# A change to a kernel

A Trainium2 kernel in raw Bass. Each change is traced through the code before it is run; then its result is given, and at the end why.

## The inputs

From the reference program:

~~~python
kernel_name = 'mk_vit_tower_d2_tok_img4096_r4_d197e6'
~~~

The reference program's inputs, by name, type and shape:

~~~text
x: float32 [32, 64, 64, 2]
L0_tok_A_abslog: float32 [64, 64]
L0_tok_A_phase: float32 [64, 64]
L0_attn_Wq: float32 [1024, 1024]
L0_attn_Wk: float32 [1024, 1024]
L0_attn_Wv: float32 [1024, 1024]
L0_attn_Wo: float32 [1024, 1024]
L0_ffn_w_idx: int32 [1024, 1024]
L0_ffn_absmax: float32 [16384]
L0_ffn_bias: float32 [1024]
L1_attn_W_in: float32 [4096, 1024]
L1_attn_conv_w: float32 [2048, 4]
L1_attn_conv_b: float32 [2048]
L1_attn_Wx: float32 [96, 2048]
L1_attn_dt_ln_w: float32 [64]
L1_attn_b_ln_w: float32 [16]
L1_attn_c_ln_w: float32 [16]
L1_attn_Wdt: float32 [2048, 64]
L1_attn_dt_bias: float32 [2048]
L1_attn_A: float32 [2048, 16]
L1_attn_D_param: float32 [2048]
L1_attn_W_out: float32 [1024, 2048]
L1_ffn_W_base: float32 [1024, 1024]
L1_ffn_b_base: float32 [1024]
L1_ffn_W_router: float32 [8, 1024]
L1_ffn_A: float32 [8, 16, 1024]
L1_ffn_B: float32 [8, 1024, 16]
~~~

## The kernel

This version passes the check below. Parts that the changes do not touch are left out, as marked.

~~~python
from contextlib import ExitStack
import numpy as np
import concourse.bass as bass
from concourse import mybir
F32 = mybir.dt.float32
F32R = mybir.dt.float32r
BF16 = mybir.dt.bfloat16
I32 = mybir.dt.int32
ALU = mybir.AluOpType
ACT = mybir.ActivationFunctionType
AXX = mybir.AxisListType.X
P = 128
NSEQ, S, E = 32, 64, 1024
NMODE = 64
KC = E // P
# ... lines 16 to 29 left out
QKV0, WO0, FFN0, WIN0, GATE0, WOUT0, LA0, LB0, BASE0, NSTRIP = 0, 24, 32, 40, 56, 72, 88, 89, 90, 98
RAW = 2
# ... lines 32 to 106 left out
HALVES = 2 * KC
FG = 8
EARLY = 7
LATE = [[7], [8], [9], [10], [11], [12], [13, 14], [15]]
BY_ACT = [4 if i < 2 else 3 for i in range(HALVES)]
BY_DVE = [PAIRS - n for n in BY_ACT]
ACT0 = [sum(BY_ACT[:i]) for i in range(HALVES + 1)]
DVE0 = [sum(BY_DVE[:i]) for i in range(HALVES + 1)]
# ... lines 115 to 122 left out
def strip_use(i0, jj, n):
    return i0 // n + jj * (4 // n)
class Own:
    def __init__(self, eng, sem, start=0):
        self.eng, self.sem, self.start, self.n = eng, sem, start, 0
    def link(self, ins):
        self.n += 1
        ins.then_inc(self.sem, 1)
        self.eng.wait_ge(self.sem, self.start + self.n)
def tower(nc, ins, out, nblk=NBLK, stop=9):
    with ExitStack() as ctx:
# ... lines 134 to 151 left out
        with ExitStack() as c:
# ... lines 153 to 156 left out
            mode = sb("mode", [P, 2, S], F32, c)
            dqi = sb("dqi", [P, 2, 2, HALF], I32, c)
            dqf = sb("dqf", [P, 2, 2, HALF], BF16, c)
            sb("up_to_u", [P, (T + KC * T + (RAW + 2 * SPL) * KC * P) - (2 * S * (NSEQ + 32 + 12) + 15 * S + 4 * HALF + 2 * HALF)], F32, c)
# ... lines 161 to 172 left out
            with ExitStack() as c2:
                low = sb("low", [P, 2, FG, 4, 32], F32, c2)
                low_im = sb("low_im", [P, FG, 4, 32], F32, c2)
                high_ = sb("high", [P, 2, 2, FG, NBLK, KC, NB], F32, c2)
# ... lines 177 to 181 left out
        raw = sb("raw", [P, RAW, KC, P])
# ... lines 183 to 246 left out
        s_px = sem("s_px")
# ... lines 248 to 252 left out
        s_dqw = [sem(f"s_dqw{n}") for n in range(2)]
        s_dq = sem("s_dq")
# ... lines 255 to 259 left out
        s_raw = [sem(f"s_raw{n}") for n in range(RAW)]
        s_wh, s_wl, s_strip = sem("s_wh"), sem("s_wl"), sem("s_strip")
# ... lines 262 to 264 left out
        s_mean, s_xc, s_sq, s_squ = sem("s_mean"), sem("s_xc"), sem("s_sq"), sem("s_squ")
        s_r0, s_xh, s_xl = sem("s_r0"), sem("s_xh"), sem("s_xl")
        s_rstd, s_rT, s_gr = sem("s_rstd"), sem("s_rT"), sem("s_gr")
        s_act = sem("s_act")
        s_qk, s_perm, s_rot, s_logit = sem("s_qk"), sem("s_perm"), sem("s_rot"), sem("s_logit")
        s_ein, s_exp, s_prob, s_ptm, s_ptc = sem("s_ein"), sem("s_exp"), sem("s_prob"), sem("s_ptm"), sem("s_ptc")
        s_vT, s_vtm = sem("s_vT"), sem("s_vtm")
        s_v, s_pv, s_ao, s_ah, s_al = sem("s_v"), sem("s_pv"), sem("s_ao"), sem("s_ah"), sem("s_al")
        s_conv, s_u, s_gt = sem("s_conv"), sem("s_u"), sem("s_gt")
        s_gst = [sem(f"s_gst{n}") for n in range(2)]
        s_gin = [sem(f"s_gin{n}") for n in range(2)]
        s_wdt = [sem(f"s_wdt{n}") for n in range(2)]
        s_prm, s_prms, s_prmA, s_xs = sem("s_prm"), sem("s_prms"), sem("s_prmA"), sem("s_xs")
        s_z = sem("s_z")
        s_crow, s_cb = sem("s_crow"), sem("s_cb")
        s_bt, s_dgB = sem("s_bt"), sem("s_dgB")
        s_tr, s_duT, s_ur = sem("s_tr"), sem("s_duT"), sem("s_ur")
        s_hst, s_hld = sem("s_hst"), sem("s_hld")
        s_part, s_fin, s_dlc = sem("s_part"), sem("s_fin"), sem("s_dlc")
        s_settle = sem("s_settle")
        s_own = {n: sem(f"s_own_{n}") for n in ("norm", "soft", "conv", "scale", "prm", "sp", "y", "route")}
        s_dm, s_sp, s_sp1, s_sp2, s_dlt = sem("s_dm"), sem("s_sp"), sem("s_sp1"), sem("s_sp2"), sem("s_dlt")
        s_pd = sem("s_pd")
        s_dA, s_w, s_scan, s_p, s_acc, s_y = sem("s_dA"), sem("s_w"), sem("s_scan"), sem("s_p"), sem("s_acc"), sem("s_y")
        s_dgD = sem("s_dgD")
        s_yc = sem("s_yc")
        s_zr = sem("s_zr")
        s_xhfree = sem("s_xhfree")
        s_ln = sem("s_ln")
        s_yo = sem("s_yo")
        s_yh, s_yl = sem("s_yh"), sem("s_yl")
        s_hs = sem("s_hs")
        s_rout, s_w16, s_wTm, s_wT, s_hw, s_hwh, s_hwl = (sem(n) for n in (
            "s_rout", "s_w16", "s_wTm", "s_wT", "s_hw", "s_hwh", "s_hwl"))
        s_rex = sem("s_rex")
        s_base = sem("s_base")
        s_xfree = sem("s_xfree")
        s_updA, s_meanA, s_xcA = sem("s_updA"), sem("s_meanA"), sem("s_xcA")
        s_sqc, s_var, s_fm, s_fmc, s_lg = sem("s_sqc"), sem("s_var"), sem("s_fm"), sem("s_fmc"), sem("s_lg")
        CR_STRIP, CR_WL, CR_UPD, CR_CONV, CR_U, CR_GT = 1, 2, 4, 4, 2, 4
        CR_DM, CR_DLT, CR_SCAN, CR_Y = 2, 1, 2, 2
        block = ctx.enter_context(nc.Block())
        LNU = 4 * KC
        SCALES = 2 + 2 * KC + 1
        UPDS = 4 * KC
        def strip_done(b, i):
            return b * NSTRIP + i + 1 + CR_STRIP
        def block_in(b, k):
            return u[:, k, :] if b else hT[:, 0, k, :, :].rearrange("p b s -> p (b s)")
        def slot(b, i):
            return (b * NSTRIP + i) % SPL
        def high(b, i):
            return lb[0][:, :, :] if i == LB0 else wh[:, slot(b, i), :, :]
        def rest(b, i):
            return lb[1][:, :, :] if i == LB0 else wl[:, slot(b, i), :, :]
        def settle(eng):
            eng.sem_inc(s_settle, 1)
        def loop(eng, n):
            settle(eng)
            return eng.Fori(0, n)
        def load_codes(eng, i):
            m, q = i // 2, i % 2
            for c in range(2):
                eng.dma_start(dqi[64 * c:64 * c + 64, q, :, :],
                              ins["w_idx"][m].rearrange("(r p) x -> p r x", r=2)[:, :, q * HALF:(q + 1) * HALF]).then_inc(s_dqi[q], 16)
        @block.sync
        def _(sp):
            for r in (0, NMODE):
                sp.dma_start(mode[r:r + NMODE, 0, :], ins["abslog"]).then_inc(s_mode, 16)
                sp.dma_start(mode[r:r + NMODE, 1, :], ins["phase"]).then_inc(s_mode, 16)
            sp.dma_start(cst[:, :], ins["const"]).then_inc(s_mode, 16)
            def load_absmax(i):
                m, q = i // 2, i % 2
                sp.dma_start(dqa[:, q, :], ins["absmax"][m, :, q * HALF:(q + 1) * HALF]).then_inc(s_dqa[q], 16)
            load_codes(sp, 0)
            sp.dma_start(dg[:, :, :].rearrange("p n c -> p (n c)"), ins["dg"]).then_inc(s_diag, 16)
            load_codes(sp, 1)
            for q in range(2):
                load_absmax(q)
            for dst, src in ((wxT[:, :, :], ins["wx"]),
                             (a_sb[:, :], ins["a"]), (wr[:, :, :], ins["wr"]), (conv[:, :, :], ins["conv"]),
                             (bias[:, :, :], ins["bias"]), (lnw[0:PRM, :], ins["lnw"])):
                sp.dma_start(dst, src).then_inc(s_cst, 16)
# ... lines 348 to 354 stand in the diff
                if i >= 2:
                    m, q = (i - 2) // 2, i % 2
                    sp.wait_ge(s_dq, i - 1)
                    sp.dma_start(w_ffn[m, :, q * HALF:(q + 1) * HALF], dqw[:, q, :]).then_inc(s_dqw[q], 16)
                    if i < HALVES:
                        load_absmax(i)
            for q in range(2):
                sp.wait_ge(s_dqw[q], 16 * KC)
            sp.wait_ge(s_hT, S // 2)
            def strips(b, i0, n4, src, s0):
                with loop(sp, n4) as jj:
                    for q in range(4):
                        i = i0 + q
# ... lines 368 to 382 stand in the diff
                                first_strips(0, n, n + 1)
                    strips(b, QKV0 + 4, 5, ins["w"], 4)
                    strips(b, WO0, 2, ins["w"], WO0)
                if stop >= 3:
                    strips(b, FFN0, 2, w_ffn, 0)
                if stop >= 4:
                    strips(b, WIN0, 4, ins["w"], WIN0 - KC)
                    sp.wait_ge(s_upd, b * UPDS + 16 + CR_UPD)
                    settle(sp)
                    sp.dma_start(h0[b], h[:, :, :]).then_inc(s_hst, 16)
                    for q in range(2):
                        sp.dma_start(wdt[:, q, :], ins["wdt"][q]).then_inc(s_wdt[q], 16)
                    strips(b, GATE0, 4, ins["w"], GATE0 - KC)
                    for i in range(WOUT0, WOUT0 + 4):
                        sp.wait_ge(s_wl, b * NSTRIP + i - RAW + 1 + CR_WL)
                        sp.dma_start(raw[:, i % RAW, :, :].rearrange("p k c -> p (k c)"), ins["w"][i - KC]
                                     ).then_inc(s_raw[i % RAW], 16)
                    for m in range(2):
                        sp.wait_ge(s_dm, b * DC + m + 1 + CR_DM)
                        sp.dma_start(wdt[:, m, :], ins["wdt"][m + 2]).then_inc(s_wdt[m], 16)
                    for q in range(2):
                        sp.wait_ge(s_gst[q], b * (16 * (DC // 2)) + 16 * (DC // 2) + 16)
                    settle(sp)
                    for m in range(DC):
                        q = m % 2
                        if m >= 2 and m % 2 == 0:
                            sp.wait_ge(s_y, b * (DC // 2) + m // 2)
                        if m >= 2 and m % 2 == 1:
                            sp.wait_ge(s_yo, b * (DC // 2) + m // 2)
                        settle(sp)
                        sp.dma_start(gin[:, q, :], gates[b, m]).then_inc(s_gin[q], 16)
                        if 2 <= m < DC - 2:
                            sp.wait_ge(s_dm, b * DC + m + 1 + CR_DM)
                            sp.dma_start(wdt[:, q, :], ins["wdt"][m + 2]).then_inc(s_wdt[q], 16)
                    sp.wait_ge(s_p, (b + 1) * (DC * G - TAIL))
                    settle(sp)
                    sp.dma_start(h[:, :, :], h0[b]).then_inc(s_hld, 16)
                    strips(b, WOUT0 + 4, 3, ins["w"], WOUT0 + 4 - KC)
                    if b + 1 < nblk:
                        if b == 0:
                            sp.wait_ge(s_h0, 16)
                            sp.wait_ge(s_keep, 32)
                        sp.wait_ge(s_yl, (b + 1) * DC)
                        sp.dma_start(u[:, 0:KC, :], h0[b + 1]).then_inc(s_h, 16)
                if stop >= 5:
                    for i in range(LA0, NSTRIP):
                        sp.wait_ge(s_wl, b * NSTRIP + i - RAW + 1 + CR_WL)
                        sp.dma_start(raw[:, i % RAW, :, :].rearrange("p k c -> p (k c)"), ins["w"][i - KC]
                                     ).then_inc(s_raw[i % RAW], 16)
                if b + 1 < nblk:
                    first_strips(b + 1)
                done = {1: 0, 2: 8, 3: 16, 4: 24, 5: 32}[min(stop, 5)]
                if stop >= 5 and b == nblk - 1:
                    for m in range(0, KC, 2):
                        sp.wait_ge(s_upd, b * UPDS + 24 + m + 2 + CR_UPD)
                        sp.dma_start(out[b, :, m:m + 2, :], h[:, m:m + 2, :]).then_inc(s_out, 16)
                else:
                    if stop >= 2:
                        sp.wait_ge(s_upd, b * UPDS + done + CR_UPD)
                    else:
                        sp.wait_ge(s_h, 16 * b)
                    sp.dma_start(out[b], h[:, :, :]).then_inc(s_out, 16)
            sp.wait_ge(s_out, (nblk + (3 if stop >= 5 else 0)) * 16 + 16)
        @block.gpsimd
        def _(pool):
            pool.sem_inc(s_out, 16)
            def split(b, i0, jj=0):
                i = b * NSTRIP + jj * 4 + i0
                pool.wait_ge(s_wh, i + 1)
                pool.tensor_tensor(rest(b, i0), raw[:, i0 % RAW, :, :],
                                   high(b, i0).bitcast(F32), ALU.subtract).then_inc(s_wl, 1)
            def splits(b, i0, i1):
                for i in range(i0, i1):
                    split(b, i)
            def split_loop(b, i0, n4):
                with loop(pool, n4) as jj:
                    for q in range(4):
                        split(b, i0 + q, jj)
            pool.sem_inc(s_wl, CR_WL)
            for b in range(nblk):
# ... lines 463 to 488 left out
                if stop >= 5:
                    splits(b, LA0, NSTRIP)
        @block.scalar
        def _(act):
# ... lines 493 to 501 left out
            def masks(i):
                q = i % 2
                if i == 0:
                    converted(0)
                if i + 1 < HALVES:
                    converted(i + 1)
                act.wait_ge(s_dqf, i + 1)
                for j in range(BY_ACT[i]):
                    at = ACT0[i] + j
                    if at >= 2:
                        act.wait_ge(s_mka, at - 1)
                    A(away[:, at % 2, :, :], dqf[:, q, :, :], ACT.Abs, bias=C("minus", BY_DVE[i] + j, 1)).then_inc(s_away, 1)
                    act.wait_ge(s_away, at + 1)
                    if at >= RING_ACT:
                        act.wait_ge(s_useda, at - RING_ACT + 1)
                    A(mka[:, at % RING_ACT, :, :], away[:, at % 2, :, :], ACT.Relu, bias=C("one"), scale=-1.0).then_inc(s_mka, 1)
            def copies(g):
                for n in range(4 * g, 4 * g + 4):
                    act.wait_ge(s_filt, n + 1)
                    A(hT[:, :, :, :, 2 * n:2 * n + 2].rearrange("p b k c e -> p (b k c) e"),
                      psg[:, n % 4, :].rearrange("p (e x) -> p x e", e=2), ACT.Copy).then_inc(s_hT, 1)
            re, im = slice(0, NMODE), slice(NMODE, P)
            turns, size = wrk[:, 0, :, :], wrk[:, 1, :, :]
            turns12, size12 = coef[:, 0, :, 12:24], coef[:, 1, :, 12:24]
            masks(0)
            act.wait_ge(s_tab, TAB_SIN[0])
            for r, cos, sin in ((re, 0, 1), (im, 1, 0)):
                A(tab[r, cos, :, :], size[r, :, :], ACT.Sin, bias=C("half_pi")[r, :], scale=-1.0).then_inc(s_tabA, 1)
                A(tab[r, sin, :, :], turns[r, :, :], ACT.Sin, bias=0.0).then_inc(s_tabA, 1)
            masks(1)
            act.wait_ge(s_tab, TAB_SIN[1])
            A(tabs[:, 0, :, :], size12, ACT.Sin, bias=C("half_pi"), scale=-1.0).then_inc(s_tabA, 1)
            for n, cols in enumerate((slice(0, 4), slice(4, 12))):
                A(tabs[:, 1, :, cols], turns12[:, :, cols], ACT.Sin, bias=0.0, scale=C("turn", n, 1)).then_inc(s_tabA, 1)
            act.wait_ge(s_tab, TAB_A)
            A(gco[:, 0, :], gco[:, 0, :], ACT.Sin, bias=C("half_pi"), scale=-1.0).then_inc(s_tabA, 1)
            A(gco[:, 1, :], gco[:, 3, :], ACT.Sin, bias=0.0).then_inc(s_tabA, 1)
            act.wait_ge(s_tab, TAB_E)
            A(etab[:, :, :], etab[:, :, :], ACT.Exp).then_inc(s_tabA, 1)
            A(etabs[:, :, :], etabs[:, :, :], ACT.Exp).then_inc(s_tabA, 1)
            A(gco[:, 2, :], mode[:, 0, :], ACT.Exp).then_inc(s_tabA, 1)
            for i in range(2, EARLY):
                masks(i)
            for g in range(S // FG):
                for i in LATE[g]:
                    masks(i)
                copies(g)
            def split(b, i0, jj=0):
                act.wait_ge(s_raw[i0 % RAW], 16 * (b * (NSTRIP // RAW) + strip_use(i0, jj, RAW) + 1))
                if b or i0 >= SPL:
                    act.wait_ge(s_strip, strip_done(b, jj * 4 + (i0 - SPL)))
                A(high(b, i0), raw[:, i0 % RAW, :, :], ACT.Copy).then_inc(s_wh, 1)
            def norm(b, L):
                for k in range(KC):
                    if L and k == 0:
                        act.wait_ge(s_xcA, 3 * b + L)
                        A(xh[:, 0, 0:T // 2], xc[:, 0, 0:T // 2], ACT.Copy)
                        act.wait_ge(s_xc, b * LNU + L * KC + 1)
                        A(xh[:, 0, T // 2:T], xc[:, 0, T // 2:T], ACT.Copy).then_inc(s_xh, 1)
                    else:
                        act.wait_ge(s_xc, b * LNU + L * KC + k + 1)
                        if L == 0 and b >= 1:
                            act.wait_ge(s_xfree, b)
                        A(xh[:, k, :], xc[:, k, :], ACT.Copy).then_inc(s_xh, 1)
                    A(sq[:, k, :], xc[:, k, :], ACT.Square).then_inc(s_sq, 1)
                act.wait_ge(s_squ, 8 * b + 2 * L + 2)
                A(tA[:, :], psx[:, 1, :], ACT.Copy).then_inc(s_sqc, 1)
                act.wait_ge(s_var, 4 * b + L + 1)
                own = Own(act, s_act, b * U_ACT + min(L, 3) + L // 3)
                own.link(A(tA[:, :], psx[:, 1, :], ACT.Ln, bias=C("eps_ln")))
                A(tB[:, :], tA[:, :], ACT.Exp, scale=-0.5).then_inc(s_r0, 1)
            def mean_copy(b):
                act.wait_ge(s_fm, b + 1)
                A(tA[:, :], psx[:, 0, :], ACT.Copy).then_inc(s_fmc, 1)
            U_ACT = 4 + 1
            act.wait_ge(s_cst, 16 * 6)
            for b in range(nblk):
                act.preload_act_table_set(LN_EXP)
                if stop >= 2:
                    if b == 0:
                        mean_copy(0)
                    for i in range(AHEAD if b else 2):
                        split(b, i)
                    norm(b, 0)
                    if b == 0:
                        split(b, 2)
                    for j in range(KC + 1):
                        if j >= 1:
                            act.wait_ge(s_ein, b * KC + j)
                            A(sm[:, :, :], sm[:, :, :], ACT.Exp, scale=0.125).then_inc(s_exp, 1)
                        if j < KC:
                            split(b, 3 * j + 3)
                        if j >= 1:
                            act.wait_ge(s_ptm, b * KC + j)
                            if j >= 2:
                                act.wait_ge(s_pv, b * KC + j - 1)
                            A(pT[:, :], psg[:, 3, :], ACT.Copy).then_inc(s_ptc, 1)
                        if j < KC:
                            split(b, 3 * j + 4)
                        if j >= 1:
                            act.wait_ge(s_ao, b * KC + j)
                            if b == 0 and j == 1:
                                act.wait_ge(s_keep, 32)
                            A(ah[:, j - 1, :], ao[:, :, :].rearrange("p b s -> p (b s)"), ACT.Copy).then_inc(s_ah, 1)
                        if j < KC:
                            split(b, 3 * j + 5)
                            act.wait_ge(s_vtm, b * KC + j + 1)
                            if j >= 1:
                                act.wait_ge(s_pv, b * KC + j)
                            A(vf[:, :], psg[:, 2, :], ACT.Copy).then_inc(s_v, 1)
                    with loop(act, 2) as jj:
                        for q in range(4):
                            if stop >= 3:
                                split(b, WO0 + AHEAD + q, jj)
                            elif q < 1:
                                pass
                    if stop == 2:
                        for i in range(WO0 + AHEAD, FFN0):
                            split(b, i)
                if stop >= 3:
                    norm(b, 1)
                    if stop >= 4:
                        with loop(act, 2) as jj:
                            for q in range(4):
                                split(b, FFN0 + AHEAD + q, jj)
                    else:
                        for i in range(FFN0 + AHEAD, WIN0):
                            split(b, i)
                if stop >= 4:
                    norm(b, 2)
                    if b == 0:
                        act.wait_ge(s_h0, 16)
                    split(b, WIN0 + AHEAD)
                    with loop(act, DC // 4) as jj:
                        for q in range(4):
                            m = jj * 4 + q
                            split(b, WIN0 + AHEAD + 1 + q, jj)
                            act.wait_ge(s_conv, b * DC + m + 1 + CR_CONV)
                            A(u[:, bass.ds(m, 1), :].rearrange("p o t -> p (o t)"),
                              cv[:, q % 2, :, :].rearrange("p b s -> p (b s)"), ACT.Silu,
                              bias=conv[:, bass.ds(m, 1), TAPS:TAPS + 1].rearrange("p o t -> p (o t)")).then_inc(s_u, 1)
                    def soft(m):
                        x = psg[:, 2, :]
                        dt_bias = conv[:, m, TAPS + 1:TAPS + 2]
                        at = b * 3 * DC + 3 * m
                        act.wait_ge(s_dlt, b * DC + m + CR_DLT)
                        act.wait_ge(s_dm, b * DC + m + 1 + CR_DM)
                        A(spt[:, 0, :], x, ACT.Abs, bias=dt_bias).then_inc(s_sp, 1)
                        A(dlt[:, m % 2, :], x, ACT.Relu, bias=dt_bias).then_inc(s_sp, 1)
                        act.wait_ge(s_sp, at + 2)
                        A(x, spt[:, 0, :], ACT.Exp, scale=-1.0).then_inc(s_sp, 1)
                        act.wait_ge(s_sp, at + 3)
                        A(spt[:, 1, :], x, ACT.Identity, bias=C("one")).then_inc(s_sp1, 1)
                        act.wait_ge(s_sp1, b * DC + m + 1)
                        A(spt[:, 0, :], spt[:, 1, :], ACT.Ln).then_inc(s_sp2, 1)
                    def settled(m):
                        act.wait_ge(s_dlt, b * DC + m + 1 + CR_DLT)
                        A(dlt[:, m % 2, :], psg[:, 2, :], ACT.Copy).then_inc(s_dlc, 1)
                    def transposed(m):
                        act.wait_ge(s_tr, b * DC + m + 1)
                        if m >= 2:
                            act.wait_ge(s_ur, b * DC * G + (m - 1) * G)
                        A(duT[:, m % 2, :], psg[:, 3, :], ACT.Copy).then_inc(s_duT, 1)
                    def diagonal(m):
                        if b * DC + m >= 2:
                            act.wait_ge(s_fin, b * DC + m - 1)
# ... lines 668 to 782 left out
                if stop >= 5:
# ... lines 784 to 796 left out
                    for i in range(BASE0 + 5, NSTRIP):
                        split(b, i)
        @block.tensor
        def _(pe):
# ... lines 801 to 821 left out
            def filters(g):
                pe.wait_ge(s_px, g + 1)
                for n in range(FG // 2):
                    at = g * FG // 2 + n
# ... lines 826 to 835 left out
            for g in range(S // FG):
# ... lines 837 to 840 left out
            pe.wait_ge(s_dq, HALVES)
            def strip(b, i0, jj, bank, X, Xl, start=True, stop_=True, k0=0, between=None):
                pe.wait_ge(s_wl, b * NSTRIP + jj * 4 + i0 + 1 + CR_WL)
                s_ = slot(b, i0)
                n = 0
                for w_, x_ in ((wh, X), (wl, X), (wh, Xl)):
                    for k in range(KC):
# ... lines 848 to 852 left out
                        if n == 2 * KC and isinstance(jj, int) and i0 + 4 * jj == NSTRIP - 1:
                            ins_.then_inc(s_xfree, 1)
                        if n == 2 * KC and isinstance(jj, int) and i0 + 4 * jj == WOUT0 - 1:
# ... lines 856 to 871 left out
            def pair_of(b, i0, banks, X, Xl, ready):
                def highs(k):
                    ready[0](k)
                    for s in range(2):
                        for n, w_ in enumerate((wh, wl)):
                            mm(psg[:, banks[s], :], w_[:, slot(b, i0 + s), k, :], X[:, k, :], start=(k == 0 and n == 0), stop=False)
                def lows(s, ks):
                    for k in ks:
                        ready[1](k)
                        ins_ = mm(psg[:, banks[s], :], wh[:, slot(b, i0 + s), k, :], Xl[:, k, :], start=False, stop=(k == KC - 1))
                        if k == KC - 1:
                            ins_.then_inc(s_strip, 1)
                for s in range(2):
                    pe.wait_ge(s_wl, b * NSTRIP + i0 + s + 1 + CR_WL)
                return highs, lows
            def strip_pair(b, i0, banks, X, Xl, ready, L):
                highs, lows = pair_of(b, i0, banks, X, Xl, ready)
# ... lines 889 to 917 left out
            def out_rest(b, i0, p, X, Xl):
                for m in range(2, KC):
                    upd(b, 8 * p + m - 3)
                    strip(b, i0 + m % 4, m // 4, m % 4, X, Xl)
            def out_loop(b, i0, p, X, Xl, ready, L):
                upd(b, 8 * p + 1 - 3)
                strip_pair(b, i0, (0, 1), X, Xl, ready, L)
                out_rest(b, i0, p, X, Xl)
            for b in range(nblk):
# ... lines 927 to 1005 left out
                if stop >= 4:
# ... lines 1007 to 1091 left out
                    def out_highs(m, bank, ks):
                        for k in ks:
                            i = WOUT0 + 2 * m + k // KC
                            if k in (YH_ORDER[0], YH_ORDER[KC]):
                                pe.wait_ge(s_wl, b * NSTRIP + i + 1 + CR_WL)
# ... lines 1097 to 1183 left out
                if stop >= 5:
                    norm(b, 3)
                    upd(b, 24)
                    for i in (LA0, BASE0):
                        pe.wait_ge(s_wl, b * NSTRIP + i + 1 + CR_WL)
# ... lines 1189 to 1231 left out
                    pe.wait_ge(s_wl, b * NSTRIP + LB0 + 1 + CR_WL)
# ... lines 1233 to 1240 left out
        def _(v):
# ... lines 1242 to 1255 left out
            def masks(i):
                q = i % 2
                v.wait_ge(s_dqf, i + 1)
                if i >= 2:
                    weights(i - 2)
                for j in range(BY_DVE[i]):
                    at = DVE0[i] + j
                    if at >= RING_DVE:
                        v.wait_ge(s_usedd, at - RING_DVE + 1)
                    ts(mkd[:, at % RING_DVE, :, :], dqf[:, q, :, :], C("code", j, 1), None, ALU.is_equal).then_inc(s_mkd, 1)
            def weights(i):
                q = i % 2
                v.wait_ge(s_useda, ACT0[i + 1])
                v.wait_ge(s_dqa[q], i // 2 * 16 + 16)
                if i >= 2:
                    v.wait_ge(s_dqw[q], i // 2 * 16)
                tt(dqw[:, q, :], psx[:, q, :], dqa[:, q, :], ALU.mult).then_inc(s_dq, 1)
            def reduce_turns(turns, size, ang, tmp, rest):
                own.link(ts(tmp, ang, 1.0 / (2 * PI), ROUND, ALU.mult, ALU.add))
                own.link(ts(tmp, tmp, ROUND, None, ALU.subtract))
                own.link(stt(rest, tmp, -TURN_HI, ang, ALU.mult, ALU.add))
                own.link(stt(rest, tmp, -TURN_LO, rest, ALU.mult, ALU.add))
                own.link(ts(turns, rest, PI_IN, -PI_IN, ALU.min, ALU.max))
                own.link(stt(size, turns, -1.0, turns, ALU.mult, ALU.max))
            own.link(tt(reg, ph.unsqueeze(2).to_broadcast([P, S, 32]),
                        C("t32").unsqueeze(1).to_broadcast([P, S, 32]), ALU.mult))
            masks(0)
            reduce_turns(reg, reg2, reg, reg2, tab[:, 0, :, :])
            assert own.n == TAB_SIN[0], own.n
            masks(1)
            ang12, tmp12 = coef[:, 0, :, 0:12], coef[:, 1, :, 0:12]
            own.link(tt(ang12, ph.unsqueeze(2).to_broadcast([P, S, 12]),
                        C("t12").unsqueeze(1).to_broadcast([P, S, 12]), ALU.mult))
            reduce_turns(coef[:, 0, :, 12:24], coef[:, 1, :, 12:24], ang12, tmp12, tabs[:, 0, :, :])
            assert own.n == TAB_SIN[1], own.n
            reduce_turns(gco[:, 3, :], gco[:, 0, :], ph, gco[:, 5, :], gco[:, 4, :])
            assert own.n == TAB_A, own.n
            la = mode[:, 0, :]
            own.link(tt(etab[:, :, :], la.unsqueeze(2).to_broadcast([P, S, 32]),
                        C("t32").unsqueeze(1).to_broadcast([P, S, 32]), ALU.mult))
            own.link(tt(etabs[:, :, :], la.unsqueeze(2).to_broadcast([P, S, 12]),
                        C("t12").unsqueeze(1).to_broadcast([P, S, 12]), ALU.mult))
            assert own.n == TAB_E, own.n
            masks(2)
            masks(3)
            v.wait_ge(s_tabA, 11)
            for t in range(2):
                own.link(tt(tab[:, t, :, :], tab[:, t, :, :], etab[:, :, :], ALU.mult))
            for t in range(2):
                own.link(tt(tabs[:, t, :, :], tabs[:, t, :, :], etabs[:, :, :], ALU.mult))
            v.wait_ge(s_tabA, 12)
            are, aim, ea, phw, den, t1, t2, gre, gim = (gco[:, n, :] for n in (0, 1, 2, 3, 4, 5, 6, 7, 8))
            own.link(tt(are, are, ea, ALU.mult))
            own.link(tt(aim, aim, ea, ALU.mult))
            own.link(ts(are, are, 1.0, None, ALU.subtract))
            own.link(tt(den, la, la, ALU.mult))
            own.link(tt(t1, phw, phw, ALU.mult))
            own.link(tt(den, den, t1, ALU.add))
            own.link(v.reciprocal(den, den))
            own.link(tt(t1, are, la, ALU.mult))
            own.link(tt(t2, aim, phw, ALU.mult))
            own.link(tt(t1, t1, t2, ALU.add))
            own.link(tt(gre, t1, den, ALU.mult))
            own.link(tt(t1, aim, la, ALU.mult))
            own.link(tt(t2, are, phw, ALU.mult))
            own.link(tt(t1, t1, t2, ALU.subtract))
            own.link(tt(gim, t1, den, ALU.mult))
            for e in range(2):
                g1, g2 = gco[:, 9 + 2 * e, :], gco[:, 10 + 2 * e, :]
                own.link(ts(g1, gre, C("gmix", 4 * e, 1), None, ALU.mult))
                own.link(stt(g1, gim, C("gmix", 4 * e + 1, 1), g1, ALU.mult, ALU.add))
                own.link(ts(g2, gre, C("gmix", 4 * e + 2, 1), None, ALU.mult))
                own.link(stt(g2, gim, C("gmix", 4 * e + 3, 1), g2, ALU.mult, ALU.add))
            masks(4)
            v.wait_ge(s_x, 64)
            def by_mode(n):
                return gco[:, n, :].unsqueeze(2).to_broadcast([P, S, NSEQ])
            for e in range(2):
                own.link(tt(coef[:, e, :, :], xin[:, 0, :, :], by_mode(9 + 2 * e), ALU.mult))
                x = wrk[:, :, :, :].rearrange("p e s t -> p (e s t)")[:, 0:S * NSEQ].rearrange("p (s c) -> p s c", s=S)
                own.link(tt(x, xin[:, 1, :, :], by_mode(10 + 2 * e), ALU.mult))
# ... lines 1337 to 1342 stand in the diff
                    v.wait_ge(s_filt, (g - 1) * FG // 2)
                def low_of(e):
                    return (tabs[:, e, a:z, 0:4].unsqueeze(3).to_broadcast([P, FG, 4, 32]),
                            tab[:, e, a:z, :].unsqueeze(2).to_broadcast([P, FG, 4, 32]))
                for e in range(2):
                    for blk in range(NBLK):
                        tt(high_[:, g % 2, e, :, blk, :, :],
                           coef[:, e, a:z, blk * NB:(blk + 1) * NB].unsqueeze(2).to_broadcast([P, FG, KC, NB]),
                           tabs[:, e, a:z, 4:12].unsqueeze(3).to_broadcast([P, FG, KC, NB]), ALU.mult)
                if g >= 1:
                    v.wait_ge(s_px, g)
                own.link(tt(low_im[:, :, :, :], *low_of(1), ALU.mult))
# ... lines 1355 to 1361 stand in the diff
                for i in LATE[g]:
                    masks(i)
            for i in range(HALVES - 2, HALVES):
                weights(i)
            def newton(own, var, eps, r0, r):
                own.link(stt(var, var, eps, r0, ALU.add, ALU.mult))
                own.link(stt(var, var, -0.5, r0, ALU.mult, ALU.mult))
                own.link(stt(r, var, 1.5, r0, ALU.add, ALU.mult))
            def centre(b, L, k):
                if L:
                    mean = psx[:, 2:4, :].rearrange("p a t -> p (a t)")[:, T // 2:3 * T // 2]
                    tt(xc[:, k, :], h[:, k, :], mean, ALU.subtract).then_inc(s_xc, 1)
                else:
                    tt(xc[:, k, :], block_in(b, k), psx[:, 0, :], ALU.subtract).then_inc(s_xc, 1)
            def centre_halves(b, L):
                v.wait_ge(s_meanA, 3 * b + L)
                tt(xc[:, 0, 0:T // 2], h[:, 0, 0:T // 2], psx[:, 2, T // 2:T], ALU.subtract).then_inc(s_xcA, 1)
                v.wait_ge(s_mean, 4 * b + L + 1)
                tt(xc[:, 0, T // 2:T], h[:, 0, T // 2:T], psx[:, 3, 0:T // 2], ALU.subtract).then_inc(s_xc, 1)
            def norm(b, L):
                def low(k):
                    v.wait_ge(s_xh, b * LNU + L * KC + k + 1)
                    tt(xl[:, k, :], xc[:, k, :], xh[:, k, :].bitcast(F32), ALU.subtract).then_inc(s_xl, 1)
                if L == 0 and b >= 1:
                    for k in range(KC):
                        low(k)
                else:
                    if L:
                        centre_halves(b, L)
                    else:
                        v.wait_ge(s_mean, 4 * b + 1)
                        v.wait_ge(s_cst, 16 * 6)
                        centre(b, 0, 0)
                    for k in range(KC):
                        if k >= 1:
                            centre(b, L, k)
                        if k >= 2:
                            low(k - 2)
                    low(KC - 2)
                    low(KC - 1)
                v.wait_ge(s_r0, 4 * b + L + 1)
                newton(Own(v, s_own["norm"], b * 13 + 3 * L + min(L, 1)), psx[:, 1, :], C("eps_ln"), tB[:, :],
                       rstd[:, :] if L else psx[:, 1, :])
                if L == 0:
                    r = psx[:, 1, :].rearrange("p (b s) -> p b s", b=NB)
                    own = Own(v, s_own["scale"], b * SCALES)
                    own.link(tt(rcos[:, :, :], over_b("cos"), r, ALU.mult))
                    own.link(tt(rsin[:, :, :], over_b("sin"), r, ALU.mult))
            def scaled(b, at, x):
                Own(v, s_own["scale"], b * SCALES + at).link(tt(x, x, rstd[:, :], ALU.mult))
            def hk(m):
                return h[:, m, :] if isinstance(m, int) else h[:, bass.ds(m, 1), :].rearrange("p o t -> p (o t)")
            def start_sum(b, L):
                settle(v)
                v.memset(hs[:, :], 0.0).then_inc(s_hs, 1)
            def add_to_sum(b, L, m):
                v.wait_ge(s_upd, b * UPDS + (L - 1) * 8 + m + 1 + CR_UPD)
                v.wait_ge(s_hs, (3 * b + L - 1) * KC + m + 1)
                tt(hs[:, :], hs[:, :], hk(m), ALU.add).then_inc(s_hs, 1)
            HALVES_OF_T = ((slice(0, T // 2), s_updA), (slice(T // 2, T), s_upd))
            def add_loop(b, i0, which, L=None):
                if L is not None:
                    start_sum(b, L)
                for m in range(KC):
                    if True:
                        q = m % 4
                        if which == 1:
                            v.wait_ge(s_base, b * KC + m + 1)
                        else:
                            v.wait_ge(s_strip, strip_done(b, m + i0))
                        if which is None:
                            if m == 0 and b >= 1:
                                v.wait_ge(s_out, 16 * b + 16)
                            if m < KC - 1:
                                tt(h[:, m, :], block_in(b, m), psg[:, q, :], ALU.add).then_inc(s_upd, 1)
                            else:
                                for cols, done in HALVES_OF_T:
                                    tt(h[:, m, cols], block_in(b, m)[:, cols], psg[:, q, cols], ALU.add).then_inc(done, 1)
                        elif which == 0 and m == KC - 1:
                            own = Own(v, s_own["scale"], b * SCALES + m + 2)
# ... lines 1442 to 1744 left out
~~~

## The check

Each version is built for the chip and then run in the instruction-level simulator with its race detector on. The run must end, and the outputs must be finite and agree with the reference within bounds. A version can fail by a data race, a semaphore race, a deadlock, NaN or inf, wrong values, a read of memory that it has not written, or a refusal by the build. The simulator fills memory that was never written with NaN and refuses most reads of bytes that still belong to an earlier tile. The race detector takes semaphore waits and drains, with what follows from them, as order. Queue order serves between TensorE's matmuls and transposes, except in the row-tile case below; on another engine it does not order a compute instruction's write after an earlier compute instruction's read, whatever the distance. It also counts as data races, when nothing orders them, two engines on one PSUM bank and 32-partition quadrant, reads included; two matmuls from different row tiles of one tiling mode into one bank and quadrant; and two Pool instructions in which different Q7 cores both read or both write the same 16 partitions, the cores being counted from each operand's start partition. A wait on an engine's compute instruction covers its earlier compute instructions. Most reads of SBUF or PSUM bytes last written under another tensor's name are refused, padding included.

## Change 1, to the kernel above

~~~diff
--- before.py
+++ after.py
@@ -348,7 +348,15 @@
             for r in (0, NMODE):
                 for ri in range(2):
                     sp.dma_start(xin[r:r + NMODE, ri, :, :], ins["x"][ri]).then_inc(s_x, 16)
+            def first_strips(b, i0=0, i1=4):
+                for i in range(i0, i1):
+                    sp.wait_ge(s_wl, b * NSTRIP + i - RAW + 1 + CR_WL)
+                    sp.dma_start(raw[:, i % RAW, :, :].rearrange("p k c -> p (k c)"), ins["w"][i]
+                                 ).then_inc(s_raw[i % RAW], 16)
             for i in range(HALVES + 2):
+                if i == HALVES:
+                    sp.wait_ge(s_px, S // FG)
+                    first_strips(0, 0, 2)
                 if i + 2 < HALVES:
                     sp.wait_ge(s_dqf, i + 1)
                     load_codes(sp, i + 2)
@@ -368,15 +376,9 @@
                         sp.wait_ge(s_wl, b * NSTRIP + jj * 4 + (i - RAW) + 1 + CR_WL)
                         sp.dma_start(raw[:, i % RAW, :, :].rearrange("p k c -> p (k c)"), src[jj * 4 + (s0 + q)]
                                      ).then_inc(s_raw[i % RAW], 16)
-            def first_strips(b, i0=0, i1=4):
-                for i in range(i0, i1):
-                    sp.wait_ge(s_wl, b * NSTRIP + i - RAW + 1 + CR_WL)
-                    sp.dma_start(raw[:, i % RAW, :, :].rearrange("p k c -> p (k c)"), ins["w"][i]
-                                 ).then_inc(s_raw[i % RAW], 16)
             for b in range(nblk):
                 if stop >= 2:
                     if b == 0:
-                        first_strips(0, 0, 2)
                         for n in (2, 3, 1):
                             sp.dma_start(h0[n], hT[:, n, :, :, :].rearrange("p k b s -> p k (b s)")).then_inc(s_keep if n > 1 else s_h0, 16)
                             if n > 1:
@@ -1337,6 +1339,7 @@
                 own.link(tt(coef[:, e, :, :], coef[:, e, :, :], x, ALU.add))
                 if e == 0:
                     masks(5)
+            masks(6)
             def powers(g):
                 a, z = g * FG, (g + 1) * FG
                 if g >= 2:
@@ -1355,7 +1358,6 @@
                 own.link(tt(low[:, g % 2, :, :, :], *low_of(0), ALU.mult))
                 tt(low[:, g % 2, :, :, :], low[:, g % 2, :, :, :], low_im[:, :, :, :], ALU.add).then_inc(s_px, 1)
             powers(0)
-            masks(6)
             for g in range(S // FG):
                 if g + 1 < S // FG:
                     powers(g + 1)
~~~

### Trace

1. The hunks, in order.
 - Sync queue, first hunk: `first_strips` is defined earlier. At `i == HALVES` (16) there is a new `wait_ge(s_px, S // FG)` and `first_strips(0, 0, 2)`, which writes `raw` slots 0 and 1 and increments `s_raw[0]`, `s_raw[1]`.
 - Sync queue, second hunk: the old definition and the old call, behind the `s_dqw` and `s_hT` waits, go.
 - Vector, third and fourth hunks: `masks(6)` moves ahead of `powers(0)`. Among others, it touches `dqf`, `mkd`, `dqw`, `dqa`, `psx`, `s_mkd`, `s_dq`.

2. What do the bytes of `raw` hold before? The context `c` closes before `raw` is allocated, so they overlap. The pad formula subtracts `2*S*(NSEQ+32+12)` = 9728 words (`coef`, `tab`, `tabs` sizes), 15·64 = 960 (`gco` and `mode`) and 6·HALF. `mode` takes 128, so the hidden earlier tensors take 10560. With HALF = 512, `mode` ends at word 10688, `dqi` at 12736, `dqf` at 13760. The other side reads T + KC·T + raw + strips; with T = 512, `raw` lies at 4608 to 6656, if laid out in formula order (lines 177 to 181 are left out). It therefore covers tables or `coef`.

3. Is the last read of those tables over? Vector's `powers(g)` reads `tabs` and `tab`, and its last instruction does `then_inc(s_px, 1)`. Calls run g = 0..7, so `s_px` is 1, 2, ... 8. A wait for 8 covers all eight and every earlier Vector instruction, the `xin` and `gco` reads included. Scalar's Sin writes precede through `s_tabA`; the `xin` loads through `s_x` ≥ 64. The load is ordered.

4. The removed delay also guarded later writers: Scalar's `split` writes `wh`, Pool's writes `wl`, both once `s_raw` arrives. `SPL` must be 4: loops of four use static slots, and the pad must not be negative (4608 + 2048 + 8192 = 14848, pad 1088). `wh` slots 0 and 1 are then 6656 to 8704, again tables. `wl` starts at 10752: slot 0 covers `dqi`, and slot 1 (11776 to 12800) covers the rest of `dqi` and 64 words of `dqf` half 0.

5. Could Pool overwrite `dqi` too soon? Conversion is called in Scalar's `masks` (its body is left out). Scalar issues `split` after all masks and `copies(7)`, and Pool waits `s_wh`, which covers them.

6. Could Pool overwrite `dqf` half 0 while Vector's `masks(14)` reads it? Sync reached i = 16 having waited only `s_dq` ≥ 14 at i = 15. That increment is `weights(13)`, which Vector issues inside `masks(15)`, after `masks(14)`. A wait on it covers the earlier `masks(14)`. The strip DMA follows that wait, so reads of half 0 are finished. Half 1, read by `masks(15)`, starts at 13248, inside `wl` slot 2; strip 2 loads only after the kept `s_dqw` waits at 16·KC. That closes it.

7. Deadlock at the new wait? `powers(7)` is issued at g = 6, before `masks(13)`, and `s_dq` ≥ 14 is later still on Vector. So at i = 16 `s_px` is already 8. `weights(14)` needs `s_dqw[0]` ≥ 112: halves 0, 2, ..., 12, stored by i = 14. `weights(15)` needs half 13, stored at i = 15. Nothing waits on the delayed queue.

8. Counts: `first_strips` waits `s_wl` ≥ 0 and ≥ 1; Pool's `sem_inc(s_wl, CR_WL)` gives 1. Each `s_raw` gets 16 as before; strips 2 and 3 follow with waits of 2 and 3.

9. `masks(6)` earlier: it needs `s_dqf` ≥ 7, from Scalar's `masks(5)`. `weights(4)` needs `s_dqw[0]` ≥ 32 (halves 0 and 2, stored at i = 2 and 4) and absmax 4, loaded at i = 4 after `s_dq` ≥ 3 from `masks(4)`. Ring waits need TensorE on halves up to 6; its order there is left out, but `EARLY = 7` places halves 0 to 6 ahead of the filter groups on Scalar. No `own.link` count moves, and `powers` shares no buffer with it in the printed lines.

10. PSUM: the strip splits touch none, and `pe.wait_ge(s_dq, HALVES)` still stands before the first block. The Trainium skill requires a dependent access to wait for a DMA's full increment of 16, and `split` waits exactly that.

11. The riskiest access is Pool's write of `wl` slot 1 over `dqf`, closed by `sp.wait_ge(s_dq, i - 1)` at i = 15. The hidden layout and TensorE order leave some doubt; a pass is forecast.

Verdict before the run: it passes the check (chance of passing: 82 in 100).

### Result

The version failed with a data race.

~~~text
RaceCondition: Single-core race (core 0)
WRITE(sb_xh) without proper synchronization with prior op READ(sb_dqw) that updates s_dqw0 to 128, but this WRITE only waited on s_dqw0 >= 112. The prior op is SDMA packets on HWDGE queue of SP (qSPDynamicHW) engines 0,1,2,3,4,5,6,7,8,9,10,11,12,13,14,15 (#80 on engine 0).
Prior Instruction I-164 :  SP DMACopy wait:S[s_dq]>=15 out=[dt.float32@w_ffn_dequantized_set+917504:[[1024, 128], [1, 512]]] in=[dt.float32@sb_dqw_set:[[1024, 128], [1, 512]]] queue=qSPDynamicHW mode=Copy oob_is_err=True cce_op=AluOpType.bypass single_packet=False ant_dge_precooked=True  update:S[s_dqw0]+=16
Current Instruction I-4016 : ACT Activation wait:S[s_xc]>=5 out=[dt.float32r@sb_xh_set+2048:[[4096, 128], [1, 512]]] in=[dt.float32@sb_xc_set+2048:[[4096, 128], [1, 512]], 0, 1, 0] func=ActivationFunctionType.Copy  update:S[s_xh]++1
~~~

## Trying a fix

The message sets Scalar's write of `xh` at offset 2048, which is k = 4 in `norm(0, 0)` (`s_xc` >= 5), against the DMA that reads `dqw` half 0 and takes `s_dqw0` to 128. That DMA stores half 14, issued at i = 16 after `s_dq` >= 15. The two tensors therefore share bytes. The writer's 112 comes from `weights(14)`, through Vector's `s_xc`.

Before the change, `first_strips(0, 0, 2)` followed both `s_dqw` waits for 128, so Scalar inherited them through `s_raw` in its splits. The moved call stands ahead of the stores of halves 14 and 15.

A repair can give the `xh` writes both full counts. Waiting in Scalar's `norm` leaves the early strips and splits alone, and covers half 15 too.

~~~diff
--- before.py
+++ after.py
@@ -555,4 +555,7 @@
                 A(high(b, i0), raw[:, i0 % RAW, :, :], ACT.Copy).then_inc(s_wh, 1)
             def norm(b, L):
+                if b == 0 and L == 0:
+                    for q in range(2):
+                        act.wait_ge(s_dqw[q], 16 * KC)
                 for k in range(KC):
                     if L and k == 0:
~~~

Each `s_dqw` gets eight increments of 16, so 128 means that every store from its half has finished reading. Scalar's `xh` writes then follow both stores, and Vector's `low` follows through `s_xh`. The stores need only `weights(14)` and `weights(15)`, which Vector issues before any `centre`, so no cycle forms. The remaining risk is another overlay in left-out lines that leaned on the old delay before the first splits; a pass is forecast. Chance of passing: 82 in 100.

The patched version passed the check.

The pass bears out the cause. The waits cure the fault at the `xh` writes and keep the early strips, but they hold Scalar at `norm(0, 0)` until both stores are done. The message names half 14 alone, so no run shows that half 15 needs its wait. The forecast's "need only `weights(14)` and `weights(15)`" is too narrow: both stores also stand behind `sp.wait_ge(s_px, S // FG)` and the `s_wl` waits of `first_strips(0, 0, 2)`. Vector's `powers(7)`, issued before `weights(14)`, and Pool's `sem_inc` meet these, so still no cycle forms. The patched version was not run on a chip.

## Why change 1 failed

The rule is the check's: a write on Scalar must be ordered, by waits or what follows from them, after a DMA's earlier read of its bytes. A chip does not supply that order either: the Trainium skill's DMA page says that only the full completion increment shows that a DMA is done, so `w_ffn` could receive centred activations.

The trace in hindsight. Step 4 went wrong: "The removed delay also guarded later writers: Scalar's `split` writes `wh`, Pool's writes `wl`". It assumed that the list ended there. The next Scalar call, `norm(b, 0)`, writes `xh` and `sq`, and the trace never asked what had occupied those bytes.

The trace followed `dqi` and `dqf` but treated `dqw` only as a matter of waits that can be met, in steps 7 and 9. Nothing else printed on the way to `norm` awaits the full counts: `weights` asks for at most 112, and `pe.wait_ge(s_dq, HALVES)` shows that `dqw` was written, not that it was read out. That was enough to see that the only printed order behind the last `dqw` reads had gone. Step 6 used the kept `s_dqw` waits for strip 2, but `split(b, 2)` comes after `norm(b, 0)`. Step 11 therefore named the wrong access as the riskiest. Step 8 also miscounts `s_wl`: `CR_WL` is 2, not 1, so the first two waits ask for 1 and 2, Pool's `sem_inc` gives 2, and strips 2 and 3 wait for 3 and 4. These waits can still be met, so this slip did not cause the failure. The counts in steps 6, 7 and 9 hold.

To carry over. When a DMA is moved ahead of a semaphore wait on its queue, follow its completion to every later access on the engines that wait for it, directly or through others, not only the first consumer. Check that each access that relied on the wait is still ordered some other way: a write over bytes that a store reads must be ordered after those reads, for example by a wait for that store's full count.
